# A change to a kernel

A Trainium2 kernel in Tile. Each change is traced through the code before it is run; then its result is given, and at the end why.

## The inputs

From the reference program:

~~~python
kernel_name = 'mk_adj_resnorm_d1_adj_512_9267eb'
def setup_inputs(seed: int = 0):
    np.random.seed(seed)
    _w = jnp.asarray
    def _rec_inputs():
        import jax
        import jax.numpy as jnp
        _gk = jax.random.key(seed)
        x = -0.0002928 + 1 * jax.random.normal(jax.random.fold_in(_gk, 1), (16, 1024, 512), jnp.float32)
        _w = (1.0 + jnp.arange(1024, dtype=jnp.float32)) ** -0.5
        _w = _w / _w.mean()
        _pij = jnp.clip(0.00390625 * _w[:, None] * _w[None, :], 0.0, 1.0)
        _a = jax.random.uniform(jax.random.fold_in(_gk, 2), (1024, 1024)) < _pij
        _af = _a.astype(jnp.float32)
        adj = _af
        return x, adj
    x, adj = _rec_inputs()
    def _L0_gnn_setup():
        import jax, jax.numpy as jnp
        import numpy as np
        B, N, D, H = (4, 2048, 512, 8)
        HD = D // H
        key = jax.random.key(seed)
        ks = jax.random.split(key, 10)
        x = jax.random.normal(ks[0], (B, N, D), dtype=jnp.float32)
        adj = (jax.random.uniform(ks[1], (N, N)) < 0.1).astype(jnp.float32)
        s = 1.0 / np.sqrt(D)
        Wq = jax.random.normal(ks[2], (D, D), dtype=jnp.float32) * s
        Wk = jax.random.normal(ks[3], (D, D), dtype=jnp.float32) * s
        Wv = jax.random.normal(ks[4], (D, D), dtype=jnp.float32) * s
        Wo = jax.random.normal(ks[5], (D, D), dtype=jnp.float32) * s
        bq = jnp.zeros((D,), jnp.float32)
        bk = jnp.zeros((D,), jnp.float32)
        bv = jnp.zeros((D,), jnp.float32)
        bo = jnp.zeros((D,), jnp.float32)
        return {'x': x, 'adj': adj, 'Wq': Wq, 'bq': bq, 'Wk': Wk, 'bk': bk, 'Wv': Wv, 'bv': bv, 'Wo': Wo, 'bo': bo}
    _L0_gnn_all = _L0_gnn_setup()
    _L0_gnn_in = {k: v for k, v in _L0_gnn_all.items() if k in ('Wq', 'bq', 'Wk', 'bk', 'Wv', 'bv', 'Wo', 'bo', )}
    del _L0_gnn_all
    return {
        "x": x,
        "adj": adj,
        "L0_gnn_Wq": _L0_gnn_in["Wq"],
        "L0_gnn_bq": _L0_gnn_in["bq"],
        "L0_gnn_Wk": _L0_gnn_in["Wk"],
        "L0_gnn_bk": _L0_gnn_in["bk"],
        "L0_gnn_Wv": _L0_gnn_in["Wv"],
        "L0_gnn_bv": _L0_gnn_in["bv"],
        "L0_gnn_Wo": _L0_gnn_in["Wo"],
        "L0_gnn_bo": _L0_gnn_in["bo"],
    }
~~~

## The kernel

This version passes the check below. Parts that the changes do not touch are left out, as marked.

~~~python
from contextlib import ExitStack
import concourse.bass as bass
import concourse.tile as tile
from concourse import mybir
from concourse.bass import ds, ts
from concourse.bass_types import dram_disjoint_views
from concourse.masks import make_identity
from concourse._compat import with_exitstack
F32 = mybir.dt.float32
BF16 = mybir.dt.bfloat16
I32 = mybir.dt.int32
AF = mybir.ActivationFunctionType
OP = mybir.AluOpType
AX = mybir.AxisListType
HEADS = 8
# ... lines 16 to 19 left out
OWN = (2, 1, 2, 3, 4, 5, 5, 7)
BLOCKS = (0, 0, 0, 0, 0, 0, 1, 5)
DEGREE = (8, 8, 8, 8, 8, 8, 16, 80)
AHEAD = 8
KG_BUFS, Q_BUFS, QT_BUFS, PV_BUFS, Y_BUFS = 8, 5, 3, 5, 6
NO_ROW = 65536.0
LONE, ONE_KEY, ONE_KEY_AT, ONE_KEY_LAST = 64, 1, (7, 4), (3, 0)
PAIRED_FROM, SPARED = 2, 56
LONE_TILE, MORE_TILE, MORE_AT = 8, 9, (5, 0)
CUT = 0.0158
LAZY = 2
# ... lines 31 to 34 left out
ROWS = 3
# ... lines 36 to 39 left out
SEGMENT = 64
TOP = 8
# ... lines 42 to 45 left out
NORMS_AT = 18
LOOK_FROM = -17
REST_FROM = {7: -24, 6: -6}
PRODUCT = 0.86
SUM = 0.87
TRANSPOSE = 0.44
LEAD_SHARE = 3.3
# ... lines 53 to 59 stand in the diff
    B, N, D = x.shape
    HD = D // HEADS
    NPAIR = D // P
    NT = N // P
    HALF = N // 2
    scale = 1.0 / HD ** 0.5
    with tc.tile_pool(name="gwork", bufs=1) as work, tc.tile_pool(name="gsmall", bufs=2) as small, \
            tc.tile_pool(name="gpsum", bufs=1, space=bass.MemoryType.PSUM) as psum:
        W = dict(W)
        for name, w in (("k", wk), ("v", wv)):
            W[name] = work.tile([P, NPAIR, D], F32, name=f"g_w{name}")
# ... lines 71 to 73 left out
        with tc.For_i(0, B, 1) as b:
# ... lines 75 to 89 left out
            for hp in range(NPAIR):
                qk = []
# ... lines 92 to 169 left out
):
    nc = tc.nc
    B, N, D = x.shape
    HD = D // HEADS
    NPAIR = D // P
    NT = N // P
    HALF = N // 2
    HD2 = D // 2
    scale = 1.0 / HD ** 0.5
    assert N == 1024 and D == 512 and HD == 64 and max(BLOCKS) <= NT
    NS = sum(BLOCKS)
    NB = NS + sum(OWN)
    first = [sum(BLOCKS[:t]) for t in range(NT)]
# ... lines 183 to 189 left out
    NBT = NB - OWN[ONE_KEY]
    assert OWN[ONE_KEY] == 1 and BLOCKS[ONE_KEY] == 0
    const = ctx.enter_context(tc.tile_pool(name="const", bufs=1))
    ident = const.tile([P, P], F32, name="ident")
    make_identity(nc, ident)
    W = {}
    for name in "qo":
        W[name] = const.tile([P, NPAIR, D], F32, name=f"w{name}")
    bias_qk = const.tile([P, 2 * NPAIR], F32, name="bias_qk")
    bo_bc = const.tile([P, D], F32, name="bo_bc")
# ... lines 200 to 204 left out
    with ExitStack() as main:
        one = main.enter_context(tc.tile_pool(name="one", bufs=1))
        work = main.enter_context(tc.tile_pool(name="work", bufs=1))
        small = main.enter_context(tc.tile_pool(name="small", bufs=4))
# ... lines 209 to 215 stand in the diff
        nc.gpsimd.memset(neg_one, -1.0)
        mean = one.tile([P, 1], F32, name="mean")
        nc.gpsimd.memset(mean, 1.0 / N)
        SPAN = N
        place = work.tile([P, SPAN], F32, tag="place", name="place", bufs=1)
        nc.gpsimd.iota(place, pattern=[[1, SPAN]], base=1, channel_multiplier=0, allow_small_or_imprecise_dtypes=True)
        placed = one.tile([P, max(BLOCKS)], F32, name="placed")
        nc.gpsimd.iota(placed, pattern=[[P, max(BLOCKS)]], base=1, channel_multiplier=1, allow_small_or_imprecise_dtypes=True)
        query = one.tile([P, NT], F32, name="query")
        nc.gpsimd.iota(query, pattern=[[P, NT]], base=0, channel_multiplier=1, allow_small_or_imprecise_dtypes=True)
        before = one.tile([P, P], F32, name="before")
# ... lines 227 to 237 stand in the diff
        nc.gpsimd.memset(found_place, NO_ROW)
        last_place = one.tile([1, 1], F32, name="last_place")
        nc.gpsimd.memset(last_place, float(N))
        query_row, query_row0 = (one.tile([P, NS], I32, name=name) for name in ("query_row", "query_row0"))
        absent = one.tile([P, NK + 2], F32, name="absent")
        check = one.tile([P, 2 * NT + 3], F32, name="check")
        nc.gpsimd.memset(check[:, 2 * NT + 2:], 0.0)
        lone_hat = one.tile([P, B // 2], F32, name="lone_hat")
# ... lines 246 to 250 left out
        lone = one.tile([P, 1], F32, name="lone")
        lone_norm = one.tile([P, PAIRED_FROM], F32, name="lone_norm")
        ends = one.tile([P, 2, B], F32, name="ends")
        asked, ranked = (one.tile([P, NT, 2 + TOP], F32, name=name) for name in ("asked", "ranked"))
# ... lines 255 to 259 left out
        ADJ = []
# ... lines 261 to 267 left out
        q_rows = [dram.tile([N, D], F32, name=f"q_rows_{i}") for i in range(ROWS)]
# ... lines 269 to 287 left out
        bias_rows = work.tile([2 * NPAIR, D + HEADS], F32, tag="pv0", name="bias_rows", bufs=3)[:, 0:P]
        bv_rows = work.tile([NPAIR, D + HEADS], F32, tag="pv0", name="bv_rows", bufs=3)[:, 0:P]
# ... lines 290 to 296 stand in the diff
            load_w(B21, wk[HD2:D, :])
            load_w(B12[0], wv[0:HD2, :])
            load_w(B22, wv[HD2:D, :])
            for _ in range(5):
                yield
            load_w(W["o"], wo)
# ... lines 303 to 309 left out
            left = P - 8 * (B - PAIRED_FROM)
            nc.scalar.dma_start(more_rows[P - left:, :], zeros[0:left, 0:D])
            nc.vector.tensor_scalar(before, place[:, 0:P], -1.0, query[:, 0:1], op0=OP.add, op1=OP.is_gt)
            yield
            nc.vector.tensor_tensor(T1, B12[0], B11, op=OP.subtract)
            nc.vector.tensor_tensor(T2, B22, T1, op=OP.subtract)
            combined.append(True)
            yield
# ... lines 318 to 323 stand in the diff
            nc.scalar.dma_start(bv_rows, bv.rearrange("(c p) -> c p", p=P))
        def bias_setup():
            pb = fill_psum("pb")
# ... lines 327 to 330 left out
            bv_col = one.tile([P, NPAIR], F32, name="bv_col")
# ... lines 332 to 341 left out
            nc.vector.tensor_tensor(bo_bc, pb, bo_bc, op=OP.add)
        def bias_norms():
            bk_bc = work.tile([P, D], F32, tag="y", name="bk_bc", bufs=Y_BUFS)
            broadcast(bk_bc, bk)
            yield
            yield
            n4 = small.tile([P, NPAIR], F32, name="bk_norms", bufs=1)
            nc.vector.tensor_tensor(bk_bc, bk_bc, bk_bc, op=OP.mult)
# ... lines 350 to 371 stand in the diff
        def later_last(k, fn):
            rest.setdefault(now[0] + k, []).append(fn)
        def most(t, scratch, copied):
            nc.vector.tensor_tensor(scratch, ADJ[t], place, op=OP.mult)
            nc.vector.max(out=asked[:, t, 2:], in_=scratch)
            nc.scalar.activation(copied, ADJ[t], AF.Copy, accum_out=asked[:, t, 1:2])
        def ranks():
            yield
            for t in range(NT):
                ADJ.append(work.tile([P, N], F32, tag="kvg", name=f"adj_{t}", bufs=KG_BUFS))
# ... lines 382 to 418 left out
            nc.sync.dma_start(ranked[0:LONE, 0, :], order[0:LONE, :])
            nc.sync.dma_start(ranked[LONE:, 0, :], order[LONE + P:2 * P, :])
            nc.sync.dma_start(ranked[:, ONE_KEY, :], order[LONE:LONE + P, :])
            yield
            yield
            nc.vector.tensor_copy(asked_row[:, 0:NT], ranked[:, :, 0])
            known.append(True)
            places = work.tile([NT, D], F32, tag="y", name="places", bufs=Y_BUFS)[:, 0:P]
# ... lines 427 to 433 stand in the diff
            nc.vector.tensor_scalar(off, ranked[:, :, 2:3], 0.0, N + 1.0, op0=OP.is_le, op1=OP.mult)
            nc.vector.tensor_tensor(ranked[:, :, 2:3], ranked[:, :, 2:3], off, op=OP.add)
            nc.vector.tensor_scalar(ranked[:, :, 2:], ranked[:, :, 2:], -1.0, None, op0=OP.add)
            yield
            for tiles, K in ((slice(0, short), SHORT_KEYS), *((slice(t, t + 1), OWN[t]) for t in range(short, NT))):
                n = tiles.stop - tiles.start
                rows, at = ranked[:, tiles, 2:2 + K], own[tiles.start]
# ... lines 441 to 452 left out
        def more_ranks():
            A, M, L, X = range(4)
            for col, at, lo, hi in ((A, 0, SPARED, SPARED + P), (M, 0, LONE + P, 2 * P), (M, LONE, LONE + P, 2 * P), (L, 0, 0, SPARED), (L, SPARED, 0, SPARED)):
                nc.sync.dma_start(others[at:at + hi - lo, col, :], order[lo:hi, :])
            spare, n = LONE - SPARED, B - PAIRED_FROM
# ... lines 458 to 464 left out
            w = one.tile([P, 6 + n], F32, name="shifts")
# ... lines 466 to 490 left out
            nc.vector.tensor_copy(key_row[:, at + 3:at + 4], others[:, X, 2:3])
            missing, rows = absent[:, NK:NK + 2], others[:, M, 2:4]
            nc.vector.tensor_scalar(missing, rows, 0.0, None, op0=OP.is_lt)
            nc.vector.scalar_tensor_tensor(key_row[:, at + 1:at + 3], missing, NO_ROW, rows, op0=OP.mult, op1=OP.max)
# ... lines 495 to 501 stand in the diff
        def lookups():
            at = NS + NK
            groups = [[NS + own[t] + i for i in range(OWN[t])] for t in range(NT)]
            groups += [[first[t] + i for i in range(BLOCKS[t])] for t in range(len(SHORT), NT)]
            groups.append(list(range(at, at + 4)))
            for i, group in enumerate(groups):
                while i >= NT and i < len(groups) - 1 and len(SHORT) + i - NT not in listed:
# ... lines 509 to 516 left out
                def copy(lo=lo, hi=hi):
                    if lo == at:
                        nc.vector.scalar_tensor_tensor(
                            found_place[:, at + 1:at + 3], shifts[0].to_broadcast([P, 2]), N + 1.0, found_place[:, at + 1:at + 3],
                            op0=OP.mult, op1=OP.add,
                        )
                        nc.vector.scalar_tensor_tensor(
                            found_place[:, at + 3:], shifts[1], N + 1.0, found_place[:, at + 3:], op0=OP.mult, op1=OP.add
                        )
                    nc.vector.tensor_copy(place_row[:, lo:hi], found_place[:, lo:hi])
                    looked.append(lo)
                later(3, copy)
        shifts, looked = [], []
# ... lines 530 to 535 left out
        listed = set()
        def edges(t):
            nb, J, K = BLOCKS[t], DEGREE[t], OWN[t]
# ... lines 539 to 577 left out
            po = fill_psum(f"poff_{t}")
# ... lines 579 to 595 left out
            step = min(nb, HALF // (J + 3))
            assert step * J <= D
            for i0 in range(0, nb, step):
                n = min(step, nb - i0)
                g0 = first[t] + i0
                pg = fill_psum(f"pe_{t}_{i0}")
                g = pg[:, 0:n * (J + 3)].rearrange("p (n j) -> p n j", n=n)
                for i in range(n):
# ... lines 604 to 610 stand in the diff
                    op=OP.is_equal,
                )
                nc.vector.tensor_tensor(m, g[:, :, 0:J], m, op=OP.mult)
                nc.vector.tensor_reduce(e[:, 1, :], m, axis=AX.X, op=OP.add)
# ... lines 615 to 617 left out
                nc.vector.tensor_copy(query_row[:, g0:g0 + n], g[:, :, J + 2])
                nc.vector.tensor_copy(query_row0[:, g0:g0 + n], g[:, :, J + 1])
            for i0 in range(0, nb, 4):
                n = min(4, nb - i0)
                pt = fill_psum(f"pof_{t}_{i0}")
                for i in range(n):
                    nc.tensor.transpose(pt[:, ts(i, P)], of[:, ts(i0 + i, P)], ident)
                yield
                nc.scalar.copy(
                    sums[:, first[t] + i0:first[t] + i0 + n, :], pt[:, 0:n * P].rearrange("p (n q) -> p n q", n=n)
# ... lines 628 to 634 stand in the diff
            if b < B:
                if b and not known:
                    waiting.append((b, t))
                    return
                X[b, t] = work.tile([P, D], F32, tag="x", name=f"x_{b}_{t}", bufs=3)
                if b:
                    gather_x(X[b, t], b, t)
                else:
                    nc.sync.dma_start(X[b, t], x[b, ds(t * P, P), :])
        def transpose_x(b, t):
            def pe():
                xs = X.pop((b, t))
                p = fill_psum(f"pxT_{b}_{t}")
                for c in range(NPAIR):
                    nc.tensor.transpose(p[:, ts(c, P)], xs[:, ts(c, P)], ident)
                def out():
                    XT[b, t] = work.tile([P, D], F32, tag="xT", name=f"xT_{b}_{t}", bufs=4)
                    nc.scalar.copy(XT[b, t], p)
                    n = b * NT + t + 3
                    if t == 0 and b >= PAIRED_FROM:
                        if not merged(b):
                            BOTH[b // 2] = work.tile([P, 2, NPAIR, P], F32, tag="place", name=f"both_{b}", bufs=1)
                        nc.scalar.copy(
# ... lines 658 to 664 stand in the diff
                        later(2, lambda: load_x(n // NT, n % NT))
                    else:
                        load_x(n // NT, n % NT)
                    if t % 2 and (b, t) != (0, 1):
                        later(1, combine)
                def combine():
# ... lines 671 to 677 stand in the diff
                    nc.vector.tensor_tensor(s[2], x0[:, 0:HD2], x1[:, 0:HD2], op=OP.subtract)
                    nc.vector.tensor_tensor(s[1], s[0], x0[:, 0:HD2], op=OP.subtract)
                    nc.vector.tensor_tensor(s[3], x0[:, HD2:D], s[1], op=OP.subtract)
                    SX[b, t // 2] = s
                later(1, out)
            return [(TRANSPOSE, pe, lambda: (b, t) in X)]
# ... lines 684 to 690 stand in the diff
                    del PS[name]
                    later(1, lambda: out(p))
            return [(PRODUCT, lambda c=c: unit(c), ready) for c in range(NPAIR)]
        def squares(name, s, sums, scale=1.0):
            for h in range(NPAIR):
                sq = work.tile([P, P], BF16, tag="sq", name=f"sq_{name}_{h}", bufs=2)
                nc.scalar.activation(sq, s[:, ts(h, P)], AF.Square, scale=scale, accum_out=sums[:, h:h + 1])
# ... lines 698 to 701 left out
        def pair(b, j):
            tt = 2 * j, 2 * j + 1
            R = {}
            def new_kv(i):
                KV[b, tt[i]] = work.tile([P, 2 * D], F32, tag="kv", name=f"kv_{b}_{tt[i]}", bufs=5)
# ... lines 707 to 715 stand in the diff
                nc.scalar.copy(kv[:, 0:D], p)
                later_last(1, lambda: norm(b, tt[i], kv[:, 0:D]))
            def out_v(i, p):
                nc.scalar.copy(KV[b, tt[i]][:, D:], p)
                send(i)
            def send(i):
                assert b < PAIRED_FROM or gathered[0] >= start[max(0, b // 2 * 2 - 2)]
                kv = KV[b, tt[i]]
                rows, base = kv_of(b)
                for lo, hi in ((0, LONE), (LONE + P, 2 * P)) if b and tt[i] == 0 else ((tt[i] * P - (LONE if b and tt[i] == 1 else 0), None),):
                    hi = lo + P if hi is None else hi
                    part = slice(0 if lo % P == 0 or hi - lo == P else LONE, P if hi - lo == P or lo else LONE)
# ... lines 728 to 733 left out
            def add_v():
                kv = [KV.pop((b, t))[:, D:] for t in tt]
# ... lines 736 to 740 left out
                        nc.vector.tensor_tensor(VSUM[b], VSUM[b], v, op=OP.add)
            def mean_pe():
# ... lines 743 to 749 stand in the diff
                    set_up[b] = True
                    nc.vector.tensor_reduce(gmax[:, b:b + 1], NRM.pop(b), axis=AX.XY, op=OP.max)
                later(1, out)
            def lone_product():
                def high(a):
                    return a.bitcast(BF16).rearrange("p (n two) -> p n two", two=2)[:, :, 1]
                def pe():
                    p = fill_psum(f"phat_{b}")
                    both = BOTH.pop(b // 2)
                    for c in range(NPAIR):
                        nc.tensor.matmul(
                            p, high(both[:, 0, c, :]), high(W["q"][:, c, :]), start=(c == 0), stop=(c == NPAIR - 1)
                        )
                    norms = small.tile([P, HEADS], F32, tag="hat", name=f"hat_{b}", bufs=1)
                    def out():
                        for h in range(HEADS):
                            sq = work.tile([P, P], BF16, tag="sq", name=f"sq_hat_{b}_{h}", bufs=2)
                            nc.scalar.activation(
                                sq[:, 0:HD], p[:, ts(h, HD)], AF.Square, scale=scale, accum_out=norms[:, h:h + 1]
                            )
                    later_last(1, out)
                    later(3, lambda: nc.vector.tensor_reduce(lone_hat[:, b // 2:b // 2 + 1], norms, axis=AX.X, op=OP.max))
# ... lines 772 to 778 stand in the diff
            if j == 0 and b >= PAIRED_FROM:
                q0 = []
                if merged(b):
                    q0 = product(f"pq_{b}_0", lambda c: BOTH[b // 2][:, 1, c, :], W["q"], lambda p: out_q(0, p), lambda: (b, 0) in XT)
                    q0 += lone_product()
            n = b * NT + 2 * j + 2
            xt = [u for t in (n, n + 1) if t < B * NT for u in transpose_x(t // NT, t % NT)]
            if (b, j) == (0, 0):
                def plain(i, name, top, bottom, out):
                    def unit(c):
                        if c == 0:
                            PS[name] = fill_psum(name)
                        w = top() if c < 2 else bottom
                        nc.tensor.matmul(PS[name], XT[b, tt[i]][:, ts(c, P)], w[:, c % 2, :], start=(c == 0), stop=(c == 3))
                        if c == 3:
                            p = PS.pop(name)
                            later(1, lambda: out(i, p))
                    return [(PRODUCT, lambda c=c: unit(c), None) for c in range(NPAIR)]
                units = q0 + q1 + xt
                for i in range(2):
                    units += plain(i, f"pk_{i}", lambda: B11, B21, out_k)
                for i in range(2):
                    units += plain(i, f"pv_{i}", lambda: B12[0], B22, out_v)
                return units
            def a(i, h):
# ... lines 804 to 815 stand in the diff
                    l = left()
                    if any(l is t for t in SX[b, j][:3]):
                        busy["s"] -= 1
                    for c in range(2):
                        nc.tensor.matmul(
                            R[bank], l[:, ts(c, P)], right[:, c, :], start=(first and c == 0), stop=(c == 1),
                            skip_group_check=True,
                        )
                    later(1, after)
                return [(2 * PRODUCT, pe, ready)]
            def half_of(i, v):
                return KV[b, tt[i]][:, D:] if v else KV[b, tt[i]][:, 0:D]
# ... lines 828 to 831 left out
            def key_done(i):
                landed(i)
                k = half_of(i, False)
                later_last(1, lambda: norm(b, tt[i], k))
            def copied(name, i, v, bank="x"):
                def fn():
                    if (b, tt[i]) not in KV:
                        new_kv(i)
                    nc.scalar.copy(half_of(i, v), R[bank])
                    R[name] = True
                return fn
            def added(i, v, bank):
                nc.vector.tensor_tensor(half_of(i, v), R[bank], half_of(i, v), op=OP.add)
            def s(i):
                return lambda: SX[b, j][i - 1]
            def out_v1():
                if "g" not in R:
                    later(1, out_v1)
                    return
                added(1, True, "z")
                landed(1)
                R["v1"] = True
            def out_v0():
                added(0, True, "z")
                landed(0)
                busy["z"] = False
            def out_k1():
# ... lines 859 to 912 stand in the diff
                out=y, out_offset=None, in_=x_rows,
                in_offset=bass.IndirectOffsetOnAxis(ap=asked_row[:, t:t + 1], axis=0), element_offset=b * N * D,
# ... lines 915 to 923 left out
        def load_y(b, t, k=None):
            if k is None:
                Y[b, t] = work.tile([P, D], F32, tag="y", name=f"y_{b}_{t}", bufs=Y_BUFS)
            else:
                if k % 2 == 0:
                    tag = ("t1", "t2", "t3", "t4", "b11", "b21", "b22")[k // 2 % 7]
                    wide.append(work.tile([P, 2, D], F32, tag=tag, name=f"y_{b}_{t}", bufs=1))
# ... lines 931 to 940 left out
        def load_lone(b):
            Y[b, "mean"] = work.tile([P, D], F32, tag="y", name=f"means_{b}", bufs=Y_BUFS)
            for i in range(2):
                nc.sync.dma_start(
                    Y[b, "mean"][SPARED * i:SPARED * (i + 1), :], mean_rows[b - 1 + i:b + i, :].to_broadcast([SPARED, D])
                )
# ... lines 947 to 959 stand in the diff
        def finish(b, t):
            mean_row = t == ONE_KEY and b >= PAIRED_FROM
            plain = bool(fronts) or mean_row
            biased = not plain and now[0] < total and number(b, t) in (*SPILL, -1)
            if not plain and not biased and (b, t) != closes[total - 1]:
                nc.vector.tensor_tensor(Y[b, t], Y[b, t], bo_bc, op=OP.add)
# ... lines 966 to 973 left out
            units = product(f"po_{b}_{t}", lambda c: OT[b, t][:, ts(c, P)], W["o"], out)
            if biased:
                def bias():
# ... lines 977 to 981 left out
        def complete(b, t, p, plain):
# ... lines 983 to 988 left out
            else:
                second = bool(half)
                if not second:
                    half.append([small.tile([P, 2, 5], F32, name="stats_2", bufs=5)])
                st2 = half[0][0]
                st = st2[:, int(second), :]
            if plain:
                nc.vector.tensor_tensor(y, p, y, op=OP.add)
            nc.vector.scalar_tensor_tensor(
# ... lines 998 to 1004 stand in the diff
            def power():
                nc.gpsimd.tensor_tensor(st[:, 3:4], st[:, 2:3], neg_half[0:n, :], op=OP.pow)
# ... lines 1007 to 1068 left out
        KG, QG, PV, PSUM, QT, RDEN, V1 = {}, {}, {}, {}, {}, {}, {}
# ... lines 1070 to 1105 left out
        def gather(n):
# ... lines 1107 to 1145 left out
            KG[n] = work.tile([P, 2 * D], F32, tag=tag, name=f"kvg_{n}", bufs=bufs)
# ... lines 1147 to 1152 left out
        S = {}
        QK = {}
        def products(n):
            b, t, i = blocks[n]
            if t == 0 and i == 0 and b < PAIRED_FROM:
                norms = small.tile([P, NPAIR], F32, tag="lone", name=f"lone_{b}", bufs=1)
                later_last(0, lambda q=QT[b, t]: squares(f"q_{b}", q, norms, lone))
                later(2, lambda: nc.vector.tensor_reduce(lone_norm[:, b:b + 1], norms, axis=AX.X, op=OP.max))
            if i < OWN[t]:
# ... lines 1162 to 1169 stand in the diff
        def exponentials(n):
            b, t, i = blocks[n]
            if i == 0:
                PV[n] = work.tile([P, D + HEADS], F32, tag="pv0", name=f"pv_{n}", bufs=3)
            else:
# ... lines 1175 to 1187 stand in the diff
                for h in range(HEADS):
                    nc.scalar.activation(
                        pv[:, ts(h, HD)], v[:, ds(D + h * HD, HD)], AF.Copy, scale=pv[:, D + h:D + h + 1]
                    )
                return
            nc.vector.tensor_tensor(
                pv[:, 0:D].rearrange("p (h d) -> p h d", d=HD),
# ... lines 1195 to 1315 left out
        done, coming, spilled, gathered, fronts, guarded = [], [], [], [0], [], []
        total = len(blocks)
# ... lines 1318 to 1325 left out
        def paced(share, n):
            if n >= total:
                return share
            b = blocks[n][0]
            return share * load_of(n) * (start[b + 1] - start[b]) / sum(load_of(m) for m in range(start[b], start[b + 1]))
        def next_unit(units):
            for i, (cost, _, ready) in enumerate(units[:LOOK]):
                if not ready or ready():
                    return i
                if cost == TRANSPOSE:
                    return None
            return None
        prep = {}
        for t, n in REST_FROM.items():
            prep.setdefault(n, []).append(edges(t))
        prep.setdefault(BIAS_AT, []).append(bias_setup())
        prep.setdefault(NORMS_AT, []).append(bias_norms())
        prep.setdefault(CHECKS_AT, []).append(checks())
        preps = [loads(), ranks()]
        prep.setdefault(start[B - 1] + 8, []).append(guard())
        prep.setdefault(start[1], []).append(bias_pieces())
        prep.setdefault(MORE_RANKS_AT, []).append(more_ranks())
        prep.setdefault(LOOK_FROM, []).append(lookups())
        with tc.manual_schedule():
# ... lines 1350 to 1367 left out
            while n < total or plan or rest or urgent or done or finishing or spilled or lone_tiles or not guarded:
# ... lines 1369 to 1373 left out
                elif n in start:
                    b = start.index(n)
                    left = sum(u[0] for u in fronts)
# ... lines 1377 to 1446 left out
                while known and waiting:
                    load_x(*waiting.pop(0))
# ... lines 1449 to 1458 left out
def kernel(**inputs):
# ... lines 1460 to 1466 left out
    for name in _INS:
        a = _np.ascontiguousarray(inputs[name])
        arrays[f"in_{name}_dram"] = a
        args.append(nc.dram_tensor(f"in_{name}_dram", a.shape, _mybir.dt.from_np(a.dtype), kind="ExternalInput").ap())
    for i, (shape, dtype) in enumerate(_OUTS):
        dt = _mybir.dt.from_np(_np.dtype(dtype))
        args.append(nc.dram_tensor(f"out_{i}_dram", shape, dt, kind="ExternalOutput").ap())
# ... lines 1474 to 1478 left out
~~~

## The check

Each version is built for the chip and then run in the instruction-level simulator with its race detector on. The run must end, and the outputs must be finite and agree with the reference within bounds. A version can fail by a data race, a semaphore race, a deadlock, NaN or inf, wrong values, a read of memory that it has not written, or a refusal by the build. The simulator fills memory that was never written with NaN and refuses most reads of bytes that still belong to an earlier tile. Tile gives a tile its slot at its first write; tiles of one tag take their slots in the order in which the code first writes them, while other ready work may be reordered; a deadlock over slots is found when the kernel is built.

## Change 1, to the kernel above

~~~diff
--- before.py
+++ after.py
@@ -53,7 +53,7 @@
 START_SHARE = 2.0
 LAST_SHARE = 3.4
 BIAS = 0.22
-LOOK = 10
+LOOK = 12
 P = 128
 def tile_general(tc, ident, W, wk, wv, bias_qk, bo_bc, x, adj, out):
     nc = tc.nc
@@ -209,7 +209,7 @@
         psum = main.enter_context(tc.tile_pool(name="psum", bufs=1, space=bass.MemoryType.PSUM))
         dram = main.enter_context(tc.tile_pool(name="dram", bufs=1, space=bass.MemoryType.DRAM))
         def fill_psum(name):
-            return psum.tile([P, HALF], F32, tag="fill", name=name, bufs=4)
+            return psum.tile([P, HALF], F32, tag="fill", name=name, bufs=3)
         neg_half = one.tile([P, 1], F32, name="neg_half")
         nc.gpsimd.memset(neg_half, -0.5)
         neg_one = one.tile([P, 1], F32, name="neg_one")
@@ -227,11 +227,13 @@
         bq_bc = one.tile([P, D], F32, name="bq_bc")
         bk_norm = one.tile([P, 1], F32, name="bk_norm")
         bo_3 = one.tile([P, D], BF16, name="bo_3")
+        bq_3 = one.tile([P, D], BF16, name="bq_3")
         three = one.tile([P, 1], BF16, name="three")
         B11, B21, B22, T1, T2, T3, T4 = (
             work.tile([P, 2, D], F32, tag=name, name=name, bufs=1) for name in ("b11", "b21", "b22", "t1", "t2", "t3", "t4")
         )
         B12 = [None]
+        TQ = [work.tile([P, 2, HD2], F32, tag=f"tq{i}", name=f"tq{i}", bufs=1) for i in range(4)]
         sums = one.tile([P, NS, P], F32, name="sums")
         key_row, place_row = (one.tile([P, NS + NK + 4], I32, name=name) for name in ("key_row", "place_row"))
         found_place = one.tile([P, NS + NK + 4], F32, name="found_place")
@@ -290,7 +292,6 @@
         def loads():
             load_w(W["q"], wq)
             broadcast(bq_bc, bq)
-            nc.vector.tensor_scalar(bq_bc, bq_bc, scale, None, op0=OP.mult)
             yield
             B12[0] = work.tile([P, 2, D], F32, tag="kv", name="b12", bufs=5)
             load_w(B11, wk[0:HD2, :])
@@ -318,6 +319,7 @@
             nc.vector.tensor_tensor(T3, B22, B12[0], op=OP.subtract)
             nc.vector.tensor_tensor(T4, B21, T2, op=OP.subtract)
             yield
+            preps.append(query_weights())
             broadcast(bo_bc, bo)
             nc.scalar.dma_start(bias_rows[0:NPAIR, :], bq.rearrange("(c p) -> c p", p=P))
             nc.scalar.dma_start(bias_rows[NPAIR:, :], bk.rearrange("(c p) -> c p", p=P))
@@ -350,22 +352,38 @@
             nc.vector.tensor_reduce(n4, bk_bc.rearrange("p (h d) -> p h d", d=P), axis=AX.X, op=OP.add)
             nc.vector.tensor_reduce(bk_norm, n4, axis=AX.X, op=OP.max)
             n8 = small.tile([P, HEADS], F32, name="bq_norms", bufs=1)
-            nc.vector.tensor_tensor(bk_bc, bq_bc, bq_bc, op=OP.mult)
+            nc.vector.scalar_tensor_tensor(bk_bc, bq_bc, scale * scale, bq_bc, op0=OP.mult, op1=OP.mult)
             nc.vector.tensor_reduce(n8, bk_bc.rearrange("p (h d) -> p h d", d=HD), axis=AX.X, op=OP.add)
             nc.vector.tensor_reduce(bq_norm, n8, axis=AX.X, op=OP.max)
+        def pieces(r, parts):
+            nc.vector.tensor_copy(parts, r)
+            nc.vector.tensor_tensor(r, r, parts, op=OP.subtract)
+            nc.vector.tensor_copy(parts[32:33, :], r[32:33, :])
+            nc.vector.tensor_copy(parts[64:65, :], r[64:65, :])
+            nc.vector.tensor_tensor(r[64:65, :], r[64:65, :], parts[64:65, :], op=OP.subtract)
+            nc.vector.tensor_copy(parts[64:65, :], r[64:65, :])
         def bias_pieces():
             r = work.tile([P, D], F32, tag="y", name="bo_rest", bufs=Y_BUFS)
-            nc.vector.tensor_copy(bo_3, bo_bc)
-            nc.vector.tensor_tensor(r, bo_bc, bo_3, op=OP.subtract)
-            yield
-            nc.vector.tensor_copy(bo_3[32:33, :], r[32:33, :])
-            nc.vector.tensor_copy(bo_3[64:65, :], r[64:65, :])
-            nc.vector.tensor_tensor(r[64:65, :], r[64:65, :], bo_3[64:65, :], op=OP.subtract)
-            nc.vector.tensor_copy(bo_3[64:65, :], r[64:65, :])
+            nc.vector.tensor_copy(r, bo_bc)
+            yield
+            pieces(r, bo_3)
+        def query_weights():
+            top, low = W["q"][:, 0:2, :], W["q"][:, 2:4, :]
+            nc.vector.tensor_tensor(TQ[0], top[:, :, HD2:], top[:, :, 0:HD2], op=OP.subtract)
+            nc.vector.tensor_tensor(TQ[1], low[:, :, HD2:], TQ[0], op=OP.subtract)
+            yield
+            nc.vector.tensor_tensor(TQ[2], low[:, :, HD2:], top[:, :, HD2:], op=OP.subtract)
+            nc.vector.tensor_tensor(TQ[3], low[:, :, 0:HD2], TQ[1], op=OP.subtract)
             yield
             st = small.tile([P, 1], F32, name="two", bufs=1)
             nc.vector.tensor_tensor(st, ident[:, 0:1], ident[:, 32:33], op=OP.add)
             nc.vector.tensor_tensor(three, st, ident[:, 64:65], op=OP.add)
+            r = work.tile([P, D], F32, tag="y", name="bq_rest", bufs=Y_BUFS)
+            nc.vector.tensor_copy(r[:, 0:HD2], bq_bc[:, 0:HD2])
+            nc.vector.tensor_tensor(r[:, HD2:], bq_bc[:, HD2:], bq_bc[:, 0:HD2], op=OP.subtract)
+            yield
+            pieces(r, bq_3)
+            combined.append(True)
         now, plan, rest, urgent, known, waiting, combined = [0], {}, {}, [], [], [], []
         def later(k, fn):
             plan.setdefault(now[0] + k, []).append(fn)
@@ -427,7 +445,7 @@
             nc.scalar.copy(places, pr[0:NT, 0:P])
             nc.sync.dma_start(place_of[0:N, :].rearrange("(t p) c -> t (p c)", p=P), places)
             nc.sync.dma_start(place_of[N:, :], last_place)
-            nc.vector.tensor_scalar(lone, ranked[:, 0, 1:2], 0.0, None, op0=OP.is_le)
+            nc.vector.tensor_scalar(lone, ranked[:, 0, 1:2], 0.0, scale, op0=OP.is_le, op1=OP.mult)
             nc.vector.tensor_scalar(check[:, 2 * NT:2 * NT + 1], ranked[:, 1, 1:2], 0.0, None, op0=OP.is_le)
             short = len(SHORT)
             off = small.tile([P, NT, 1], F32, name="no_key", bufs=1)
@@ -495,7 +513,7 @@
             nc.vector.tensor_scalar(missing, missing, -NEG, None, op0=OP.mult)
             yield
             for h in range(HEADS):
-                sq = work.tile([P, D], F32, tag="ysq", name=f"sq_wq_{h}", bufs=1)[:, 0:NPAIR * HD].rearrange("p (c d) -> p c d", c=NPAIR)
+                sq = work.tile([P, D], BF16, tag="ysq", name=f"sq_wq_{h}", bufs=1)[:, 0:NPAIR * HD].rearrange("p (c d) -> p c d", c=NPAIR)
                 nc.scalar.activation(sq, W["q"][:, :, ts(h, HD)], AF.Square, accum_out=wq_norm[:, h:h + 1])
                 if h % 2:
                     yield
@@ -604,7 +622,7 @@
                     nc.tensor.matmul(g[:, i, :], of[:, ts(i0 + i, P)], kl, start=True, stop=True)
                 yield
                 e = small.tile([P, 2, n], F32, tag=f"ee{n}", name=f"ee_{t}_{i0}", bufs=1)
-                m = work.tile([P, D], F32, tag="qk", name=f"em_{t}_{i0}", bufs=2)[:, 0:n * J].rearrange("p (n j) -> p n j", n=n)
+                m = work.tile([P, D], F32, tag="o", name=f"em_{t}_{i0}", bufs=2)[:, 0:n * J].rearrange("p (n j) -> p n j", n=n)
                 nc.vector.tensor_tensor(e[:, 0, :], placed[:, i0:i0 + n], g[:, :, J], op=OP.subtract)
                 nc.vector.tensor_tensor(
                     m, place[:, None, 0:J].to_broadcast([P, n, J]), e[:, 0, :, None].to_broadcast([P, n, J]),
@@ -628,7 +646,7 @@
                 )
             listed.add(t)
         BOTH = {}
-        busy = {"x": False, "z": False, "s": 0}
+        busy, ends_in = {"x": False, "z": False, "xq": False, "s": 0}, [0]
         X, XT, SX, KV, VSUM, NRM, Y, OT, PS = {}, {}, {}, {}, {}, {}, {}, {}, {}
         set_up = {}
         def load_x(b, t):
@@ -658,7 +676,7 @@
                             BOTH[b // 2].rearrange("p w c (h n) -> p h c w n", h=2)[:, b % 2],
                             p.rearrange("p (c w n) -> p c w n", c=NPAIR, w=2),
                         )
-                        sq = work.tile([P, D], F32, tag="ysq", name=f"sq_x_{b}", bufs=1)
+                        sq = work.tile([P, D], BF16, tag="ysq", name=f"sq_x_{b}", bufs=1)
                         nc.scalar.activation(sq[0:LONE, :], xs[0:LONE, :], AF.Square, accum_out=x_norm[0:LONE, b:b + 1])
                     if b * NT + t in STORED:
                         nc.sync.dma_start(residual[b * NT + t], xs)
@@ -671,7 +689,7 @@
                     if busy["s"]:
                         later(1, combine)
                         return
-                    busy["s"] = 3
+                    busy["s"] = 3 if t == 1 or (b, t) == (0, 3) else 6
                     s = [work.tile([P, HD2], F32, tag=f"s{i}", name=f"s{i}_{b}_{t}", bufs=1 + i // 4) for i in (1, 2, 3, 4)]
                     x0, x1 = XT[b, t - 1], XT[b, t]
                     nc.vector.tensor_tensor(s[0], x1[:, 0:HD2], x1[:, HD2:D], op=OP.add)
@@ -684,7 +702,12 @@
         def product(name, lhs, w, out, ready=None):
             def unit(c):
                 if c == 0:
-                    PS[name] = fill_psum(name)
+                    spare = name[:2] == "po" and not fronts and not any(busy[k] for k in ("x", "z", "xq"))
+                    if spare:
+                        ends_in[0] += 1
+                        PS[name] = psum.tile([P, HALF], F32, tag=("x", "z", "xq")[ends_in[0] % 3], name=name, bufs=1)
+                    else:
+                        PS[name] = fill_psum(name)
                 p = PS[name]
                 nc.tensor.matmul(p, lhs(c), w[:, c, :], start=(c == 0), stop=(c == NPAIR - 1))
                 if c == NPAIR - 1:
@@ -707,9 +730,9 @@
                 return KV[b, tt[i]]
             def out_q(i, p):
                 assert gathered[0] >= start[max(0, b - ROWS + 1)]
-                tag, bufs = ("q", 2) if b or j else ("y", Y_BUFS)
+                tag, bufs = ("q", 3) if b or j else ("y", Y_BUFS)
                 q = work.tile([P, D], F32, tag=tag, name=f"q_{b}_{tt[i]}", bufs=bufs)
-                nc.vector.scalar_tensor_tensor(q, p, scale, bq_bc, op0=OP.mult, op1=OP.add)
+                nc.vector.tensor_tensor(q, p, bq_bc, op=OP.add)
                 later(1, lambda: nc.sync.dma_start(q_rows[b % ROWS][ds(tt[i] * P, P), :], q))
             def out_k(i, p):
                 kv = new_kv(i)
@@ -743,7 +766,7 @@
                 p = fill_psum(f"pm_{b}")
                 nc.tensor.matmul(p[0:1, :], mean, VSUM.pop(b), start=True, stop=True)
                 def out():
-                    m = work.tile([1, D], F32, tag="q", name=f"mean_{b}", bufs=2)
+                    m = work.tile([1, D], F32, tag="q", name=f"mean_{b}", bufs=3)
                     nc.scalar.copy(m, p[0:1, :])
                     rows, base = kv_of(b)
                     nc.sync.dma_start(rows[base + N:base + N + 1, D:], m)
@@ -772,7 +795,8 @@
                 return [(4 * BIAS, pe, lambda: (b, 0) in XT)]
             def lhs(i):
                 return lambda c: XT[b, tt[i]][:, ts(c, P)]
-            q0, q1 = (
+            seven = j > 0 and (b, j) != (0, 1)
+            q0, q1 = ([], []) if seven else (
                 product(f"pq_{b}_{tt[i]}", lhs(i), W["q"], lambda p, i=i: out_q(i, p), lambda i=i: (b, tt[i]) in XT) if b == 0 or tt[i] != ONE_KEY else []
                 for i in range(2)
             )
@@ -804,12 +828,12 @@
                 return XT[b, tt[i]][:, ts(h, HD2)]
             def unit(bank, left, right, first, after, need):
                 def ready():
-                    if (b, j) not in SX or not combined or need is not None and need not in R:
+                    if (b, j) not in SX or len(combined) < 1 + (bank == "xq") or need is not None and need not in R:
                         return False
                     return not first or not busy.get(bank)
                 def pe():
                     if first:
-                        busy[bank] = bank in ("x", "z")
+                        busy[bank] = bank in ("x", "z", "xq")
                         R[bank] = fill_psum(f"p{bank}_{b}_{j}") if bank[0] == "p" else psum.tile(
                             [P, HALF], F32, tag=bank, name=f"{bank}_{b}_{j}", bufs=1
                         )
@@ -859,54 +883,95 @@
                 copied("k1", 1, False)()
                 key_done(1)
                 busy["x"] = False
-            units = []
-            if j:
-                def out_k0():
-                    added(0, False, "p2")
-                    key_done(0)
-                units += unit("x", lambda: a(0, 0), B11, True, copied("e", 0, False), None)
-                units += q0[:3]
-                units += unit("x", s(2), T2, False, copied("w", 0, True), "e")
-                units += q0[3:]
-                units += xt
-                units += unit("z", s(1), T1, True, out_v1, None)
-                units += unit("x", s(3), T3, False, copied("g", 1, True), "w")
-                units += q1
-                units += unit("x", lambda: a(1, 1), T4, False, out_k1, "g")
-                units += unit("p2", lambda: a(0, 1), B21, True, out_k0, None)
-                units += unit("z", s(4), B22, False, out_v0, "v1")
-                return units
-            def out_w():
-                nc.vector.tensor_tensor(half_of(0, True), R["p6"], half_of(0, False), op=OP.add)
-                R["w"] = True
-            def out_g():
-                new_kv(1)
-                nc.vector.tensor_tensor(half_of(1, True), R["p7"], half_of(0, True), op=OP.add)
-                R["g"] = True
             def out_k0():
-                copied("k0", 0, False)()
+                added(0, False, "p2")
                 key_done(0)
-                busy["x"] = False
-            def out_k1_added():
-                nc.vector.tensor_tensor(half_of(1, False), R["p4"], half_of(1, True), op=OP.add)
-                R["k1"] = True
-                key_done(1)
-            def out_v1_last():
-                if "k1" not in R:
-                    later(1, out_v1_last)
-                    return
-                out_v1()
-            units += unit("x", lambda: a(0, 0), B11, True, copied("e", 0, False), None)
-            units += unit("p6", s(2), T2, True, out_w, None)
-            units += q0
-            units += unit("p7", s(3), T3, True, out_g, None)
-            units += xt
-            units += unit("x", lambda: a(0, 1), B21, False, out_k0, "e")
-            units += unit("p4", lambda: a(1, 1), T4, True, out_k1_added, None)
-            units += unit("z", s(1), T1, True, out_v1_last, None)
-            units += q1
-            units += unit("z", s(4), B22, False, out_v0, "v1")
-            return units
+            kv1 = unit("x", lambda: a(0, 0), B11, True, copied("e", 0, False), None)
+            kv2 = unit("p2", lambda: a(0, 1), B21, True, out_k0, "e")
+            kv3 = unit("z", s(4), B22, False, out_v0, "v1")
+            kv4 = unit("x", lambda: a(1, 1), T4, False, out_k1, "g")
+            kv5 = unit("z", s(1), T1, True, out_v1, None)
+            kv6 = unit("x", s(2), T2, False, copied("w", 0, True), "e")
+            kv7 = unit("x", s(3), T3, False, copied("g", 1, True), "w")
+            if j == 0:
+                return kv1 + kv5 + xt + kv6 + q0 + kv2 + kv7 + q1 + kv4 + kv3
+            if not seven:
+                return kv1 + q0[:3] + kv6 + q0[3:] + xt + kv5 + kv7 + q1 + kv4 + kv2 + kv3
+            Q = {}
+            left, right = slice(0, HD2), slice(HD2, D)
+            top, low = W["q"][:, 0:2, :], W["q"][:, 2:4, :]
+            def multiply(out, l, w):
+                if any(l is t for t in SX[b, j][:3]):
+                    busy["s"] -= 1
+                for c in range(2):
+                    nc.tensor.matmul(
+                        out, l[:, ts(c, P)], w[:, c, :], start=False, stop=(c == 1), skip_group_check=True
+                    )
+            def query_unit(cost, pe, after, need, first=False):
+                def ready():
+                    if (b, j) not in SX or len(combined) < 2:
+                        return False
+                    return not busy.get("xq") if first else need in Q
+                def run():
+                    pe()
+                    later(1, after)
+                return [(cost, run, ready)]
+            def begin():
+                busy["xq"] = True
+                Q["bank"] = psum.tile([P, D], F32, tag="xq", name=f"xq_{b}_{j}", bufs=1)
+                nc.tensor.matmul(
+                    Q["bank"], three.to_broadcast([P, P]), bq_3, start=True, stop=False, skip_group_check=True
+                )
+                multiply(Q["bank"][:, right], SX[b, j][0], TQ[0])
+                multiply(Q["bank"][:, left], a(0, 0), top[:, :, left])
+            def new_q(i):
+                Q[i] = work.tile([P, D], F32, tag="q", name=f"q_{b}_{tt[i]}", bufs=3)
+            def query_copied(name, i, part):
+                nc.scalar.copy(Q[i][:, part], Q["bank"][:, left])
+                Q[name] = True
+            def query_added(i, part, p):
+                nc.vector.tensor_tensor(Q[i][:, part], p, Q[i][:, part], op=OP.add)
+            def store_q(i):
+                assert gathered[0] >= start[max(0, b - ROWS + 1)]
+                later(1, lambda: nc.sync.dma_start(q_rows[b % ROWS][ds(tt[i] * P, P), :], Q[i]))
+            def out_first():
+                new_q(0)
+                query_copied("e", 0, left)
+            def out_third():
+                new_q(1)
+                query_copied("g", 1, right)
+                query_added(1, right, Q["bank"][:, right])
+                Q["second"] = True
+            def out_last():
+                query_copied("last", 1, left)
+                store_q(1)
+                query_added(0, right, Q["bank"][:, right])
+                busy["xq"] = False
+                landed_q()
+            def landed_q():
+                Q["parts"] = Q.get("parts", 0) + 1
+                if Q["parts"] == 2:
+                    store_q(0)
+            def last_two():
+                multiply(Q["bank"][:, left], a(1, 1), TQ[3])
+                multiply(Q["bank"][:, right], SX[b, j][3], low[:, :, right])
+            def second_bank():
+                Q["p2"] = fill_psum(f"pq2_{b}_{j}")[:, left]
+                for c in range(2):
+                    nc.tensor.matmul(
+                        Q["p2"], a(0, 1)[:, ts(c, P)], low[:, c, left], start=(c == 0), stop=(c == 1)
+                    )
+            def out_second():
+                query_added(0, left, Q["p2"])
+                landed_q()
+            qu1 = query_unit(2 * PRODUCT + BIAS, begin, out_first, None, True)
+            qu6 = query_unit(
+                PRODUCT, lambda: multiply(Q["bank"][:, left], SX[b, j][1], TQ[1]), lambda: query_copied("w", 0, right), "e"
+            )
+            qu7 = query_unit(PRODUCT, lambda: multiply(Q["bank"][:, left], SX[b, j][2], TQ[2]), out_third, "w")
+            qu2 = query_unit(PRODUCT, second_bank, out_second, "e")
+            qu4 = query_unit(2 * PRODUCT, last_two, out_last, "second")
+            return qu1 + kv1 + kv5 + qu6 + kv6 + xt + qu7 + qu2 + kv7 + kv2 + qu4 + kv4 + kv3
         loaded, half, wide = {}, [], []
         def gather_x(y, b, t):
             nc.gpsimd.indirect_dma_start(
@@ -947,13 +1012,13 @@
             load_y(b, LONE_TILE)
             later(4, lambda: complete(b, LONE_TILE, Y.pop((b, "mean")), True))
         def keep_mean(b, p):
-            m = work.tile([1, D], F32, tag="q", name=f"out_mean_{b}", bufs=2)
+            m = work.tile([1, D], F32, tag="q", name=f"out_mean_{b}", bufs=3)
             nc.scalar.copy(m, p[0:1, :])
             nc.sync.dma_start(mean_rows[b:b + 1, :], m)
             if merged(b):
                 later(2, lambda: lone_tiles.append(b))
         def reload(b, t, k):
-            OT[b, t] = work.tile([P, D], F32, tag="ewg"[k % 3], name=f"oTs_{b}_{t}", bufs=1)
+            OT[b, t] = work.tile([P, D], F32, tag=f"tq{k % 3}", name=f"oTs_{b}_{t}", bufs=1)
             nc.sync.dma_start(OT[b, t], spill[b * NT + t])
             load_y(b, t, k)
             later(2, lambda: done.append((b, t)))
@@ -998,7 +1063,7 @@
                 y, bo_bc[0:n, :] if plain else p, 1.0, y, op0=OP.mult, op1=OP.add, accum_out=st[:, 0:1]
             )
             def spread():
-                sq = work.tile([P, D], F32, tag="ysq", name=f"ysq_{b}_{t}", bufs=1)
+                sq = work.tile([P, D], BF16, tag="ysq", name=f"ysq_{b}_{t}", bufs=1)
                 nc.scalar.activation(sq[0:n, :], y, AF.Square, bias=st[:, 0:1], scale=-float(D), accum_out=st[:, 2:3])
             def variance():
                 nc.vector.tensor_scalar(st[:, 2:3], st[:, 2:3], 1.0 / D ** 3, EPS, op0=OP.mult, op1=OP.add)
@@ -1162,8 +1227,8 @@
                 q = QT[b, t] if i < OWN[t] - 1 else QT.pop((b, t))
             else:
                 q = QG.pop(n)
-            QK[n] = work.tile([P, D], F32, tag="qk", name=f"qk_{n}", bufs=2)
-            nc.vector.tensor_tensor(QK[n], q, KG[n][:, 0:D], op=OP.mult)
+            QK[n] = KG[n][:, 0:D]
+            nc.vector.tensor_tensor(QK[n], q, QK[n], op=OP.mult)
         def scores(n):
             S[n] = small.tile([P, HEADS], F32, tag="s", name=f"s_{n}", bufs=4)
             nc.vector.tensor_reduce(S[n], QK.pop(n).rearrange("p (h d) -> p h d", d=HD), axis=AX.X, op=OP.add)
@@ -1175,13 +1240,13 @@
                 PV[n] = work.tile([P, D + HEADS], F32, tag="pv", name=f"pv_{n}", bufs=PV_BUFS)
             at = NK + i if t == 0 and merged(b) else own[t] + i
             bias = absent[:, at:at + 1] if i < OWN[t] else 0.0
-            nc.scalar.activation(PV[n][:, D:], S.pop(n), AF.Exp, bias=bias)
+            nc.scalar.activation(PV[n][:, D:], S.pop(n), AF.Exp, bias=bias, scale=scale)
         def by_act(n):
             b, t, i = blocks[n]
             if 0 < i < OWN[t]:
                 return True
             turn_of = b + i if b and i else n
-            return n < total - NBT and (turn_of % 5 in (1, 3) or n < NBT // 2)
+            return n < total - NBT and (turn_of % 3 == 0 or n < NBT // 2)
         def weigh(n):
             v, pv = KG.pop(n), PV[n]
             if by_act(n):
~~~

### Trace

1. The hunks in order.
- `LOOK` goes 10 to 12.
- PSUM tag `fill` goes from 4 slots to 3.
- New `bq_3` and four `TQ` tiles, tags `tq0`..`tq3`.
- `bq_bc` is no longer scaled.
- `preps.append(query_weights())` is added in `loads`.
- `bias_norms` takes `scale * scale`; `pieces` is factored out; `query_weights` writes `TQ`, `three`, `bq_3`.
- `lone` becomes 0 or `scale`.
- `sq` tiles of tag `ysq` become BF16.
- `em` moves from tag `qk` to `o`.
- `busy` gains `xq`; `busy["s"]` is 3 or 6.
- `product` may use banks `x`, `z`, `xq` for `po`.
- Tag `q` goes to 3 slots; `out_q` only adds the bias.
- `seven` drops `q0`, `q1`; `unit` may demand two entries in `combined`.
- The unit lists are rewritten and a seven-product query path is added.
- `reload` uses `tq0`..`tq2`.
- `QK` is written over the key half of `KG`.
- `Exp` gets `scale=scale`; `by_act` changes.

2. PSUM space. `fill` gives up one bank and `xq` takes one [P, 512] F32 bank, 2 KiB. The total is unchanged.

3. SBUF space, bytes per partition. Added: `TQ` 4 x 2048, `bq_3` 1024, one `q` slot 2048, in all 11264. Removed: two `qk` slots 4096, half of `ysq` 1024, and tags `e`, `w`, `g` 6144 if `reload` was their only user, in all 11264. The net is zero on that reading. Other users of those tags, and the full total, are in lines left out.

4. Is the query algebra right? `combine` gives S1 = a10+a11, S2 = S1-a00, S3 = a00-a10, S4 = a01-S2. `TQ[0]` = B12-B11, `TQ[1]` = B22-T1, `TQ[2]` = B22-B12, `TQ[3]` = B21-T2. With bias bl on the left half and br-bl on the right:
- left after `begin` is bl+P1, copied to Q0 left; `out_second` adds P2, so C11+bl;
- left after `qu6` is bl+P1+P6, copied to Q0 right;
- left after `qu7` adds P7, copied to Q1 right, plus the right half (br-bl+P5): C22+br;
- `last_two` makes left C21+bl and right br-bl+P5+P3; added to Q0 right: C12+br.

All four blocks match, and the left bias cancels where it must.

5. The bias bits. `three` is 1 at rows 0, 32 and 64. `pieces` leaves the high part in row 0, the middle part in row 32 and the low part in row 64; the other rows meet a zero weight and are finite, because `nc.vector.tensor_copy(parts, r)` fills them all. `r` for the query holds bq left, then right minus left, as step 4 needs. Operands are bf16 against bf16.

6. Accumulation flags. The bias matmul has `start=True` over all 512 columns, so it clears the bank and sets every column's bit; the Trainium skill's PSUM page says later matmuls without the flag then add. All `multiply` calls use `start=False` on halves of that bank. No second start lands in it before the tile ends. `second_bank` has its own bank.

7. Readers against writers in `xq`. `qu6` needs `"e"`, set after the ACT copy is traced; `qu7` needs `"w"`; `qu4` needs `"second"`, set after both the ACT copy and the DVE add. Each overwriting matmul is traced after the reads it must follow, and the framework orders same-bank pairs. `busy["xq"] = False` comes after the last read.

8. Lifetime of the S tiles. Key/value use S1, S2, S3 once each; query uses S1 in `begin`, S2, S3. That is 6 decrements, against 6 set. For (0,3) and t == 1 the query path is off, and the count is 3. `seven` is `j > 0 and (b, j) != (0, 1)`, which excludes the same pairs. S4 is uncounted but has two slots.

9. The key/value lists. `kv2` into `p2` adds to k0 after `"e"`; `kv5` waits in `out_v1` for `"g"`; `kv3` needs `"v1"`; `kv4` needs `"g"`. For j == 0 the same seven products are issued, now with no p4, p6, p7. The pressure on `fill` falls, which suits 3 slots.

10. Can `LOOK` 12 pull transposes too far? After `qu6`, `kv6`, `qu2` and `kv2` the list is qu7, kv7, qu4, kv4, kv3, then five units of the next pair, then two transposes at indices 10 and 11. If both ran before `qu7`, the second `xT` copy would need the slot that `qu4` and `kv4` still read, and ACT would hold it ahead of the `"g"` copy. That takes about 6 cost units in one trip. A pair costs about 19, four pairs about 75, over some 35 blocks: near 2.1 per trip. By the next trip `"w"` is set and `qu7` comes first. The pacing lines for the lead phase are left out; nothing printed reaches that case.

11. `spare` banks. A `po` tile takes `x`, `z` or `xq` only if `not fronts` and none is busy. Could `fronts` refill between c = 0 and c = 3, so that `kv1` waits on a bank whose `po` matmuls sit behind it on PE? That needs `fronts` to gain units again after it has run empty, with a `po` half issued. The loop that chooses between the lists is left out. This remains the main possible deadlock. At the end no fronts return, and three banks rotate.

12. Tag `q` with 3 slots. Q0, Q1, next Q0, then next Q1 waits for the first of the stores of Q0 and Q1; Q0's is traced after both `landed_q` calls. `qu2` stands before `qu4` in the list and shares an early need, so the store is traced before the next pair's `out_third`.

13. Scaling. Scores are unscaled and `Exp` computes exp(scale*s + bias); the mask bias stays outside the scale. `lone` carries the scale into `Square`, `lone_product` already had `scale=scale`, and `bq_norm` gets scale squared. `wq_norm` still reads unscaled weights, as before.

14. `QK` in place. The product overwrites K of `KG[n]`; `weigh` reads only `ds(D + h * HD, HD)` and the V half. Input and output cover identical elements of a two-source op, so no shifted overlap arises. A second printed reader of K does not exist.

15. Setup order. `query_weights` is appended after `combined.append(True)`, so entry two means that `TQ`, `three` and `bq_3` are traced; `len(combined) < 2` gates every query unit. `bias_pieces` copies `bo_bc` to `r` before use. The `tq` tiles taken by `reload` follow the last query pair, since they serve spilled tiles.

16. Weighing. Algebra, bits, counts and scaling all close. The riskiest new access is the `po` tile in `x`/`z`/`xq`, closed in print by `not fronts and not any(busy[k] ...)`; a deadlock there or from the wider `LOOK` is the leading alternative. The forecast is a pass.

Verdict before the run: it passes the check (chance of passing: 76 in 100).

### Result

The version deadlocked.

~~~text
DeadlockException: Deadlock detected!
Tile x_2_4_1803 (needed by I-1806, InstDMACopy from kernel.py::977) is waiting for a slot of tag 'x' of pool 'work' (bufs=3); all of that tag's slots are held by x_2_0_1356, x_2_2_1477, x_2_3_1797.
Tile both_2_1793 (needed by I-1794, InstTensorCopy from kernel.py::675) is waiting for a slot of tag 'place' of pool 'work' (bufs=1); all of that tag's slots are held by place_88.
Tile pe_6_0_1772 (needed by I-1773, InstMatmult from kernel.py::622) is waiting for a slot of tag 'fill' of pool 'psum' (bufs=3); all of that tag's slots are held by pq2_1_3_1766, pxT_2_0_1754, pxT_2_1_1759.
If the tiles on a line above must be live at the same time, raise bufs= for their tag or give some of them another tag.
  line 1539, in kernel: with _tile.TileContext(nc) as tc:
~~~

## Trying a fix

`both_2` waits for the one `place` slot, held by `place_88`. The last printed read of `place` is the `is_equal` in `edges`, traced one yield after `pe_6_0`. `pe_6_0` needs one of three `fill` slots. `pxT_2_0` keeps one until ACT copies it into `both_2`; the copy of `pxT_2_1` follows on ACT; the DVE read of `pq2_1_3` likely stands behind the add in `out_third`, which waits for an ACT copy behind these. That closes the ring; `x_2_4` only follows from it, since `x_2_0` has its square behind the same copy. A fourth slot would admit `pe_6_0`, though that alone need not break the ring. A repair can end `place` before the product in `pe` is needed. Restoring the bank would displace `xq`; a new tile costs SBUF. The row of `sums` that `edges` fills only later can hold the numbers.

~~~diff
--- before.py
+++ after.py
@@ -614,4 +614,5 @@
             step = min(nb, HALF // (J + 3))
             assert step * J <= D
+            nc.vector.tensor_copy(sums[:, first[t], 0:J], place[:, 0:J])
             for i0 in range(0, nb, step):
                 n = min(step, nb - i0)
@@ -626,5 +627,5 @@
                 nc.vector.tensor_tensor(e[:, 0, :], placed[:, i0:i0 + n], g[:, :, J], op=OP.subtract)
                 nc.vector.tensor_tensor(
-                    m, place[:, None, 0:J].to_broadcast([P, n, J]), e[:, 0, :, None].to_broadcast([P, n, J]),
+                    m, sums[:, first[t]:first[t] + 1, 0:J].to_broadcast([P, n, J]), e[:, 0, :, None].to_broadcast([P, n, J]),
                     op=OP.is_equal,
                 )
~~~

The copy needs nothing from `pe_6_0`, so `place_88` can end, ACT can fill `both_2`, and both transposes free their banks. At most 80 of 128 columns are borrowed, and the `pof` copy rewrites all 128 after the comparison has read them, an order that Tile keeps. No space is added. The risks are a left-out later read of `place`, a left-out use of that `sums` row, and a second deadlock over three `fill` slots or the spare banks. Chance of passing: 66 in 100.

The patched version passed the check.

The run confirms that ending the reads of `place` before the comparison cures the fault for the check; the patched version was not run on a chip. The change is kept whole, and no wait is added on `pe_6_0`. The two edits were run only together. The place of the DVE read of `pq2_1_3` stayed a guess at left-out lines. That a fourth `fill` bank would displace `xq` also rests on left-out lines: the printed PSUM tags take six of the eight banks. `both_2` could instead leave tag `place`, if SBUF space were freed for it.

## Why change 1 failed

A slot passes to the next tile of its tag only after every access to the old tile, even one that waits for a tile of another tag. The rule comes from the message and Tile's slot handling. Before the change, the fourth `fill` slot could let the product in `edges` run while the transposes still held theirs.

On a chip. The build stops while the instructions are being ordered, so no program exists and nothing reaches a chip.

The trace in hindsight. Step 9 went wrong: "The pressure on `fill` falls, which suits 3 slots". The key/value use does fall, but that does not make three slots enough: the step left out other `fill` users, among them `pxT`, `pq2` and the `pe_` tiles of `edges`. In the printed list `xt` stands before `qu2`, so two transposes and one query product can fill all three slots while `edges(6)` still runs.

No step visited tag `place`, where `BOTH` takes the one slot that `edges` still reads. Step 10 tested the `xT` slots and a wider `LOOK`; this case needs no pull-ahead.



Step 11's suspected `po` deadlock did not show: the patched version passed with `spare` unchanged. Step 16 named that deadlock or one from the wider `LOOK` as the leading alternative to a pass; the message shows neither.

To carry over. When a tag loses a slot, list every user of that tag with the reads that free it. Follow each read, and the work in front of it on its engine, to any tile that must first get a slot, and ask whether the tiles that hold those slots have uses left that need the first tag.
